# A change to a kernel

A Trainium2 kernel in raw Bass. Each change is traced through the code before it is run; then its result is given, and at the end why.

## The inputs

From the reference program:

~~~python
kernel_name = 'mk_prb_d1_jaxref_r8_66ae17'
_drawn_inputs = setup_inputs
def setup_inputs(seed: int=0):
    np.random.seed(seed)
    _w = jnp.asarray
    def _L0_attn_setup():
        import jax, jax.numpy as jnp
        import numpy as np
        HIDDEN = 256
        HEADS = 16
        HEAD_DIM = HIDDEN // HEADS
        NEG = -10000000000.0
        key = jax.random.key(seed)
        k1, k2, k3 = jax.random.split(key, 3)
        x = jax.random.normal(k1, (2, 256, HIDDEN), dtype=jnp.float32)
        w_qkv = jax.random.normal(k2, (HIDDEN, 3 * HIDDEN), dtype=jnp.float32) / np.sqrt(HIDDEN)
        w_out = jax.random.normal(k3, (HIDDEN, HIDDEN), dtype=jnp.float32) / np.sqrt(HIDDEN)
        return {'x': x, 'w_qkv': w_qkv, 'w_out': w_out}
    _L0_attn_in = _L0_attn_setup()
    def _L0_ffn_setup():
        import jax, jax.numpy as jnp
        import numpy as np
        BF16 = jnp.bfloat16
        E4M3 = jnp.float8_e4m3fn
        FEATURES = 256
        HIDDEN = 1024
        B, S = (4, 256)
        def _qdot(x, w, out_dtype=BF16):
            return jnp.dot(x.astype(E4M3), w.astype(E4M3), preferred_element_type=out_dtype)
        key = jax.random.key(seed)
        k1, k2, k3 = jax.random.split(key, 3)
        x = jax.random.normal(k1, (B, S, FEATURES), dtype=BF16)
        w_gating = jax.random.normal(k2, (2, FEATURES, HIDDEN), dtype=jnp.float32) / np.sqrt(FEATURES)
        w_linear = jax.random.normal(k3, (HIDDEN, FEATURES), dtype=jnp.float32) / np.sqrt(HIDDEN)
        return {'x': x, 'w_gating': w_gating, 'w_linear': w_linear}
    _L0_ffn_in = _L0_ffn_setup()
    _d = {'L0_attn_x': _L0_attn_in['x'], 'L0_attn_w_qkv': _L0_attn_in['w_qkv'], 'L0_attn_w_out': _L0_attn_in['w_out'], 'L0_ffn_w_gating': _L0_ffn_in['w_gating'], 'L0_ffn_w_linear': _L0_ffn_in['w_linear']}
    _x0 = _d['L0_attn_x']
    _d['L0_attn_x'] = jax.random.normal(jax.random.fold_in(jax.random.key(seed), 1), (16, 256, 256), dtype=_x0.dtype)
    del _x0
    return _d
def setup_inputs(seed=0):
    import zlib
    import numpy as np
    out = dict(_drawn_inputs(seed))
    spreads = {}
    factors = {}
    for name, (base, spread) in spreads.items():
        noise = np.random.default_rng([zlib.crc32(name.encode()), seed]).standard_normal(out[name].shape)
        drawn = base * np.exp(spread * noise) if base else spread * noise
        out[name] = jnp.asarray(drawn.astype(out[name].dtype))
    for name, factor in factors.items():
        out[name] = (out[name] * factor).astype(out[name].dtype)
    return out
~~~

## The kernel

This version passes the check below.

~~~python
from contextlib import ExitStack
import concourse.bass as bass
from concourse import mybir
F32 = mybir.dt.float32
F32R = mybir.dt.float32r
BF16 = mybir.dt.bfloat16
FP8 = mybir.dt.float8e4
ALU = mybir.AluOpType
ACT = mybir.ActivationFunctionType
AXIS_X = mybir.AxisListType.X
P = 128
EPS = 1e-5
MASKED = -1e30
def attention_ffn(nc, x, w_qkv, w_out, w_gating, w_linear, out):
    B, S, D = x.shape
    H = 16
    DH = D // H
    HID = w_linear.shape[0]
    KD = D // P
    TILES = B * S // P
    CT = 4
    C = CT * P
    CHUNKS = TILES // CT
    J = HID // P
    QT = S // P
    HG = 4
    PAIRS = H // 2
    UNITS = 6
    NB = 4
    ROW = P // 2 - 1
    WARM_UP = 30
    Q_SCALE = DH ** -0.5
    QLO, QHI, KHI, KLO = range(4)
    x_tiles = x.rearrange("b (t p) d -> p (b t) d", p=P)
    out_tiles = out.rearrange("b (t p) d -> b p t d", p=P)
    xt_store = nc.dram_tensor("xt_store", (B, P, 2 * KD, S), F32, kind="Internal").ap()
    ctx = ExitStack()
    with ctx:
        def sb(name, shape, dt):
            return ctx.enter_context(nc.sbuf_tensor(name, shape, dt))
        def sem(name):
            return ctx.enter_context(nc.semaphore(name))
        xres = sb("xres", [P, TILES, D], F32)
        stack = [sb(f"stack{i}", [P, PAIRS, 2, S], F32R) for i in range(NB)]
        arena = sb("arena", [P, UNITS, 2, 512], F32)
        wg_raw = arena[:, :, :, :].rearrange("p n e b -> p (n e b)")[:, 0:2 * KD * HID].rearrange("p (g k n) -> p g k n", g=2, k=KD)
        wl_raw = arena[:, :, :, :].rearrange("p n e b -> p (n e b)")[:, 2 * KD * HID:2 * KD * HID + J * D].rearrange("p (j n) -> p j n", j=J)
        w_raw = sb("w_raw", [P, KD, 4 * D], F32)
        wq_part = sb("wq_part", [P, 2, KD, 4 * D], F32R)
        wg8 = sb("wg8", [P, 2, KD, HID], FP8)
        wl8 = sb("wl8", [P, J, D], FP8)
        xn = sb("xn", [P, CT, D], F32)
        xt_part = sb("xt_part", [P, 2, KD, C], F32R)
        x8 = sb("x8", [P, KD, C], FP8)
        gate = sb("gate", [P, 2, C], BF16)
        act8 = sb("act8", [P, J, C], FP8)
        ffn = sb("ffn", [P, 2, 2, D], BF16)
        stats = sb("stats", [P, CT, 6], F32)
        mean_var = sb("mean_var", [P, CT, 2], F32)
        var_eps = sb("var_eps", [P, CT], F32)
        rstd = sb("rstd", [P, CT], F32)
        minus_half = sb("minus_half", [P, CT], F32)
        ident = sb("ident", [P, P], F32)
        zeros = sb("zeros", [2 * DH, S], F32)
        causal = sb("causal", [P, QT, P], BF16)
        masked = sb("masked", [P, 3, 512], BF16)
        xs = [sb(f"xs{i}", [P, 2, KD, S], F32R) for i in range(2)]
        qk_part = sb("qk_part", [P, 2, 4, S], F32R)
        v_aug = [sb(f"v_aug{i}", [P, QT, H, 2 * DH], F32) for i in range(3)]
        row_max = sb("row_max", [P, 2, QT, H], F32)
        neg_max = [sb(f"neg_max{i}", [PAIRS, S], F32R) for i in range(2)]
        qk_raw = w_raw[:, 1, :].rearrange("p (g a s) -> p g a s", g=2, a=2)
        y = [w_raw[:, 0, i * QT * D:(i + 1) * QT * D].rearrange("p (t d) -> p t d", t=QT) for i in range(2)]
        r_den = sb("r_den", [P, H], F32)
        o_by_q = xn[:, 0:2, :].rearrange("p t s -> p (t s)")
        ot_raw = xn[:, 2:4, :]
        o_norm = sb("o_norm", [P, S], F32)
        ot_part = xt_part[:, :, :, 0:S]
        ps = ctx.enter_context(nc.psum_tensor("ps", [P, 8, 512], F32))
        gate_ps, up_ps, xt_ps = [ps[:, i, :] for i in (0, 1)], [ps[:, i, :] for i in (2, 3)], [ps[:, i, :] for i in (4, 5)]
        max_ps, exp_ps, pv_ps, misc = ps[:, 0:3, :], ps[:, 3:5, :], ps[:, 5, :], ps[:, 6:8, :]
        down_ps = [misc[:, 0, :], misc[:, 1, :]]
        x0_in = [sem(f"x0_in{i}") for i in range(2)]
        x_in = [sem(f"x_in{i}") for i in range(CHUNKS - 1)]
        wg_in = [sem(f"wg_in{i}") for i in range(2)]
        wl_in, wq_in = sem("wl_in"), sem("wq_in")
        wg_cast = [sem(f"wg_cast{i}") for i in range(2)]
        wl_cast, wq_scaled, wq_hi_done, wq_split = sem("wl_cast"), sem("wq_scaled"), sem("wq_hi_done"), sem("wq_split")
        const_step, consts = sem("const_step"), sem("consts")
        stats_step, stats_done, eps_added, rstd_done, xn_done = sem("stats_step"), sem("stats_done"), sem("eps_added"), sem("rstd_done"), sem("xn_done")
        xt_ready, xt_hi, x8_done, xt_lo, xt_stored = sem("xt_ready"), sem("xt_hi"), sem("x8_done"), sem("xt_lo"), sem("xt_stored")
        gate_ready, up_ready, gelu_done, act_done = sem("gate_ready"), sem("up_ready"), sem("gelu_done"), sem("act_done")
        down_ready, ffn_done, residual_done = sem("down_ready"), sem("ffn_done"), sem("residual_done")
        xs_in = [sem(f"xs_in{i}") for i in range(2)]
        qk_ready = [sem(f"qk_ready{i}") for i in range(2)]
        qk_hi = [sem(f"qk_hi{i}") for i in range(2)]
        qk_lo = [sem(f"qk_lo{i}") for i in range(2)]
        v_ones, stack_zero, stack_ones = sem("v_ones"), sem("stack_zero"), sem("stack_ones")
        v_ready, v_done = sem("v_ready"), sem("v_done")
        stacked = [sem(f"stacked{i}") for i in range(2)]
        max_ready, max_done = sem("max_ready"), sem("max_done")
        qk_copied = [sem(f"qk_copied{i}") for i in range(2)]
        maxt_ready = [sem(f"maxt_ready{i}") for i in range(2)]
        neg_done = [sem(f"neg_done{i}") for i in range(2)]
        neg_in = [sem(f"neg_in{i}") for i in range(2)]
        exp_ready, exp_done = sem("exp_ready"), sem("exp_done")
        p_masked = [sem(f"p_masked{i}") for i in range(2)]
        pv_ready, o_by_q_done = sem("pv_ready"), sem("o_by_q_done")
        den_done, o_norm_done = sem("den_done"), sem("o_norm_done")
        ot_ready, ot_hi, ot_lo, ot_used = sem("ot_ready"), sem("ot_hi"), sem("ot_lo"), sem("ot_used")
        y_copied, y_done = sem("y_copied"), sem("y_done")
        y_stored = [sem(f"y_stored{i}") for i in range(2)]
        block = ctx.enter_context(nc.Block())
        def ffn_steps(step, project):
            for c in range(CHUNKS):
                step(c, c < CHUNKS - 1, c < CHUNKS - 2)
                if c >= CHUNKS - 3 and c < CHUNKS - 1:
                    project(c - CHUNKS + 3)
        def at(c, n):
            return isinstance(c, int) and c == n
        def by_head(w, which):
            return w.rearrange("p (g j u d) -> p g u d j", g=2, u=2, d=DH) if which < 2 else w
        def by_row(w, which):
            return w.rearrange("p (g u d j) -> p g u d j", g=2, u=2, d=DH) if which < 2 else w
        def settled(eng):
            eng.nop(nofuse=True)
        def has(b):
            return 0 <= b < B
        @block.sync
        def _(sp):
            def load_x(c, n, done):
                sp.dma_start(xres[:, c * CT:(c + n) * CT, :], x_tiles[:, c * CT:(c + n) * CT, :]).then_inc(done, 16)
            for i in range(2):
                half = slice(i * CT // 2, (i + 1) * CT // 2)
                sp.dma_start(xres[:, half, :], x_tiles[:, half, :]).then_inc(x0_in[i], 16)
            def load_wg(i):
                half = slice(i * HID // 2, (i + 1) * HID // 2)
                sp.dma_start(wg_raw[:, :, :, half].rearrange("p g k n -> p (g k) n"),
                             w_gating.rearrange("g (k p) n -> p (g k) n", p=P)[:, :, half]).then_inc(wg_in[i], 16)
            load_wg(0)
            load_x(1, 1, x_in[0])
            load_wg(1)
            sp.dma_start(wl_raw, w_linear.rearrange("(j p) n -> p j n", p=P)).then_inc(wl_in, 16)
            load_x(2, 1, x_in[1])
            load_x(3, 1, x_in[2])
            def store_xt(c):
                sp.wait_ge(xt_lo, KD * (c + 1))
                for i in range(C // S):
                    sp.dma_start(xt_store[bass.ds(c * (C // S) + i, 1)].rearrange("b p k s -> (b p) k s"),
                                 xt_part[:, :, :, i * S:(i + 1) * S].rearrange("p a k s -> p (a k) s").bitcast(F32)
                                 ).then_inc(xt_stored, 16)
            store_xt(0)
            sp.dma_start(w_raw[:, :, 0:3 * D], w_qkv.rearrange("(k p) n -> p k n", p=P)).then_inc(wq_in, 16)
            sp.dma_start(w_raw[:, :, 3 * D:4 * D], w_out.rearrange("(k p) n -> p k n", p=P)).then_inc(wq_in, 16)
            load_x(4, 1, x_in[3])
            for c in range(1, CHUNKS - 3):
                store_xt(c)
                if c + 4 < CHUNKS:
                    load_x(c + 4, 1, x_in[c + 3])
                if c == 1:
                    sp.wait_ge(v_ones, 4)
                sp.dma_start(stack[c - 1][3:P:4, :, :, :].rearrange("p j a s -> p (j a) s").bitcast(F32),
                             zeros[:, :].unsqueeze(1).broadcast_to([2 * DH, 2 * PAIRS, S])).then_inc(stack_zero, 16)
            sp.wait_ge(stack_zero, 16 * NB)
            for i in range(NB):
                sp.dma_start(stack[i][ROW:P:64, :, 1, :].bitcast(F32),
                             v_aug[0][0:2, 0, 0:PAIRS, :].rearrange("p h e -> p (h e)").unsqueeze(1).broadcast_to([2, PAIRS, S])
                             ).then_inc(stack_ones, 16)
            def load_xs(b):
                if b >= 2:
                    sp.wait_ge(v_ready, b - 1)
                if b == 2:
                    sp.wait_ge(xt_stored, 16 * (B - 4))
                if b == 3:
                    sp.wait_ge(xt_stored, 16 * B)
                sp.dma_start(xs[b % 2][:, :, :, :].rearrange("p a k s -> p (a k) s").bitcast(F32),
                             xt_store[b]).then_inc(xs_in[b % 2], 16)
            def fill_stack(b, g):
                sp.wait_ge(qk_lo[g], b + 1)
                if b >= NB:
                    sp.wait_ge(exp_ready, UNITS * (b - NB) + 3 * (g + 1))
                half = slice(4 * g, 4 * g + 4)
                for slot, parts in enumerate((slice(QHI, KLO), slice(QHI, KLO + 1, 2), slice(QLO, KLO, 2))):
                    sp.dma_start(stack[b % NB][slot:P:4, half, :, :].bitcast(F32),
                                 qk_part[:, g, parts, :].bitcast(F32)).then_inc(stacked[g], 16)
            def place_max(b, c):
                sp.wait_ge(neg_done[c], b + 1)
                sp.dma_start(stack[b % NB][ROW:P:64, 4 * c:4 * c + 4, 0, :].bitcast(F32),
                             neg_max[c][:, :].bitcast(F32)).then_inc(neg_in[c], 16)
            def store_y(b):
                sp.wait_ge(y_done, b + 1)
                sp.dma_start(out_tiles[b], y[b % 2][:, :, :]).then_inc(y_stored[b % 2], 16)
            sp.wait_ge(xt_stored, 16 * (B - 6))
            load_xs(0)
            load_xs(1)
            store_xt(CHUNKS - 3)
            for g in range(2):
                fill_stack(0, g)
            store_xt(CHUNKS - 2)
            load_xs(2)
            sp.wait_ge(stack_ones, 16 * NB)
            for g in range(2):
                fill_stack(1, g)
            store_xt(CHUNKS - 1)
            for s in range(B + 5):
                if s >= 2 and has(s):
                    fill_stack(s, 1)
                if has(s - 1):
                    place_max(s - 1, 1)
                if s >= 1 and has(s + 1):
                    fill_stack(s + 1, 0)
                if has(s + 3):
                    load_xs(s + 3)
                if has(s - 4):
                    store_y(s - 4)
                if has(s):
                    place_max(s, 0)
            for i in range(2):
                sp.wait_ge(y_stored[i], 16 * (B // 2))
        @block.gpsimd
        def _(pool):
            chain = [0]
            def link(ins):
                chain[0] += 1
                ins.then_inc(const_step, 1)
                pool.wait_ge(const_step, chain[0])
            nc.gpsimd.memset(minus_half[:], -0.5)
            nc.gpsimd.memset(ident[:], 0.0)
            link(nc.gpsimd.memset(causal[:], 0.0))
            link(nc.gpsimd.affine_select(ident[:], ident[:], pattern=[[1, P]], compare_op=ALU.not_equal, fill=1.0,
                                         base=0, channel_multiplier=-1))
            nc.gpsimd.affine_select(causal[:, 1, :], causal[:, 1, :], pattern=[[-1, P]], compare_op=ALU.is_ge,
                                    fill=MASKED, base=0, channel_multiplier=1).then_inc(consts, 1)
            def find_rstd(c):
                pool.wait_ge(stats_done, c + 1)
                settled(pool)
                nc.gpsimd.tensor_scalar(var_eps[:], mean_var[:, :, 1], EPS, None, ALU.add).then_inc(eps_added, 1)
                pool.wait_ge(eps_added, c + 1)
                nc.gpsimd.tensor_tensor(rstd[:], var_eps[:], minus_half[:], ALU.pow).then_inc(rstd_done, 1)
            find_rstd(0)
            find_rstd(1)
            def step(c, has_next, has_stats):
                if has_stats:
                    find_rstd(c + 2)
                for i in range(2):
                    pool.wait_ge(ffn_done, 2 * c + i + 1)
                    t = c * CT + 2 * i
                    nc.gpsimd.tensor_tensor(xres[:, bass.ds(t, 2), :], xres[:, bass.ds(t, 2), :], ffn[:, i],
                                            ALU.add).then_inc(residual_done, 1)
                if at(c, 1):
                    pool.wait_ge(wq_in, 32)
                    nc.gpsimd.tensor_scalar(w_raw[:, :, 0:D], w_raw[:, :, 0:D], Q_SCALE, None, ALU.mult).then_inc(wq_scaled, 1)
            nc.gpsimd.memset(zeros[:, :], 0.0).then_inc(v_ones, 1)
            nc.gpsimd.memset(v_aug[2][:, :, :, :], 1.0).then_inc(v_ones, 1)
            def split_qk(b, g):
                pool.wait_ge(qk_hi[g], b + 1)
                nc.gpsimd.tensor_tensor(qk_part[:, g, QLO:KLO + 1:3, :], qk_raw[:, g, :, :], qk_part[:, g, QHI:KLO, :].bitcast(F32),
                                        ALU.subtract).then_inc(qk_lo[g], 1)
            def first_batches(b):
                for g in range(2):
                    split_qk(b, g)
            ffn_steps(step, first_batches)
            def mask(b, n):
                pool.wait_ge(exp_done, UNITS * b + n + 1)
                width = P if n % 3 == 0 else 2 * P
                diag = arena[:, n, :, :].rearrange("p e (h q) -> p (e h) q", q=width)[:, :, 0:P]
                nc.gpsimd.affine_select(diag, diag, pattern=[[0, 1024 // width], [1, P]], compare_op=ALU.is_ge, fill=0.0,
                                        base=0, channel_multiplier=-1).then_inc(p_masked[n // 3], 1)
            def split_ot(b, c):
                pool.wait_ge(ot_hi, 2 * b + c + 1)
                nc.gpsimd.tensor_tensor(ot_part[:, 1, c, :], ot_raw[:, c, :], ot_part[:, 0, c, :].bitcast(F32),
                                        ALU.subtract).then_inc(ot_lo, 1)
            def add_x(b):
                pool.wait_ge(y_copied, b + 1)
                nc.gpsimd.tensor_tensor(y[b % 2][:, :, :], y[b % 2][:, :, :], xres[:, b * QT:(b + 1) * QT, :], ALU.add).then_inc(y_done, 1)
            for s in range(B + 5):
                if has(s - 2):
                    mask(s - 2, 5)
                if has(s - 3):
                    split_ot(s - 3, 1)
                if s >= 1 and has(s + 1):
                    split_qk(s + 1, 0)
                if has(s - 1):
                    mask(s - 1, 1)
                    mask(s - 1, 2)
                if has(s - 4):
                    add_x(s - 4)
                if s >= 1 and has(s + 1):
                    split_qk(s + 1, 1)
                if has(s - 1):
                    mask(s - 1, 3)
                    mask(s - 1, 4)
                if has(s - 2):
                    split_ot(s - 2, 0)
                if has(s):
                    mask(s, 0)
        @block.vector
        def _(dve):
            def tile(c, i):
                return xres[:, bass.ds(c * CT + i, 1), :].rearrange("p a d -> p (a d)")
            def find_stats(c, i):
                if at(c, 0) and i % 2 == 0:
                    dve.wait_ge(x0_in[i // 2], 16)
                elif i == 0:
                    dve.wait_ge(x_in[c - 1], 16)
                ins = nc.vector.bn_stats(stats[:, i, :], tile(c, i))
                if i == CT - 1:
                    ins.then_inc(stats_step, 1)
            def aggregate(c):
                dve.wait_ge(stats_step, c + 1)
                settled(dve)
                for i in range(CT):
                    last = nc.vector.bn_aggr(mean_var[:, i, :], stats[:, i, :])
                last.then_inc(stats_done, 1)
            def normalize(c, i):
                if i == 0:
                    dve.wait_ge(rstd_done, c + 1)
                    if not at(c, 0):
                        dve.wait_ge(xt_ready, KD * c)
                ins = nc.vector.tensor_scalar(xn[:, i, :], tile(c, i), mean_var[:, i, 0:1], rstd[:, i:i + 1],
                                              ALU.subtract, ALU.mult)
                if i == CT - 1:
                    ins.then_inc(xn_done, 1)
            def split_xt(c):
                for k in range(KD):
                    dve.wait_ge(xt_hi, KD * c + k + 1)
                    nc.vector.tensor_tensor(xt_part[:, 1, k, :], xt_ps[k][:], xt_part[:, 0, k, :].bitcast(F32),
                                            ALU.subtract).then_inc(xt_lo, 1)
            for i in range(2):
                nc.vector.memset(v_aug[i][:, :, :, :], 1.0).then_inc(v_ones, 1)
            for i in range(CT):
                find_stats(0, i)
            aggregate(0)
            for i in range(CT):
                normalize(0, i)
            dve.wait_ge(wg_in[0], 16)
            half = slice(0, HID // 2)
            nc.vector.tensor_copy(wg8[:, :, :, half], wg_raw[:, :, :, half], saturate=False).then_inc(wg_cast[0], 1)
            for i in range(CT):
                find_stats(1, i)
            dve.wait_ge(wg_in[1], 16)
            half = slice(HID // 2, HID)
            nc.vector.tensor_copy(wg8[:, 1, :, half], wg_raw[:, 1, :, half], saturate=False).then_inc(wg_cast[1], 1)
            aggregate(1)
            def split_wq(i):
                cols = slice(i * D, (i + 1) * D)
                dve.wait_ge(wq_hi_done, i + 1)
                for k in range(KD):
                    last = nc.vector.tensor_tensor(by_row(wq_part[:, 1, k, cols], i), by_head(w_raw[:, k, cols], i),
                                                   by_row(wq_part[:, 0, k, cols].bitcast(F32), i), ALU.subtract)
                last.then_inc(wq_split, 1)
            def step(c, has_next, has_stats):
                for j in range(J):
                    dve.wait_ge(gelu_done, J * c + j + 1)
                    dve.wait_ge(up_ready, J * c + j + 1)
                    settled(dve)
                    nc.vector.tensor_tensor(act8[:, j, :], up_ps[j % 2][:], gate[:, j % 2, :], ALU.mult, saturate=False).then_inc(act_done, 1)
                    if c == 0 and j == 0:
                        split_xt(0)
                    if has_next and j % 2 == 0:
                        normalize(c + 1, j // 2)
                if has_stats:
                    for i in range(CT):
                        find_stats(c + 2, i)
                if has_next:
                    split_xt(c + 1)
                if has_stats:
                    aggregate(c + 2)
                if 2 <= c <= 5:
                    split_wq(c - 2)
            def round_qk(b, g):
                dve.wait_ge(qk_copied[g], b + 1)
                if b >= 1:
                    dve.wait_ge(stacked[g], 48 * b)
                nc.vector.tensor_copy(qk_part[:, g, QHI:KLO, :], qk_raw[:, g, :, :]).then_inc(qk_hi[g], 1)
            def first_batches(b):
                for g in range(2):
                    round_qk(b, g)
            ffn_steps(step, first_batches)
            def find_max(b, n):
                dve.wait_ge(max_ready, UNITS * b + n + 1)
                if n == 0 and b >= 2:
                    dve.wait_ge(maxt_ready[1], b - 1)
                heads, qt = (4, 0) if n % 3 == 0 else (2, 1)
                width = 512 // heads
                j0 = n // 3 * 4 + (n % 3 - 1) * 2 if qt else n // 3 * 4
                for u in range(2):
                    place = (2 * (UNITS * b + n) + u) % 3
                    for i in range(heads):
                        col = PAIRS * (n // 3) + 4 * u + j0 % 4 + i
                        last = nc.vector.tensor_tensor_reduce(
                            masked[:, place, i * width:(i + 1) * width], max_ps[:, place, i * width:(i + 1) * width],
                            causal[:, 1 - qt:2, :].rearrange("p a k -> p (a k)"), 1.0, -3e38,
                            ALU.add, ALU.max, row_max[:, b % 2, qt, col:col + 1])
                    last.then_inc(max_done, 1)
            def o_to_rows(b, c):
                dve.wait_ge(pv_ready, 2 * b + c + 1)
                nc.vector.transpose(o_by_q, pv_ps).then_inc(o_by_q_done, 1)
            def normalize_o(b, c):
                done = 2 * b + c + 1
                o = o_by_q.rearrange("p (k e) -> p k e", e=2 * DH)
                dve.wait_ge(o_by_q_done, done)
                nc.vector.reciprocal(r_den[:, :], o[:, :, DH]).then_inc(den_done, 1)
                dve.wait_ge(den_done, done)
                nc.vector.tensor_tensor(o_norm[:, :].rearrange("p (k u d) -> p u k d", u=2, d=DH),
                                        o.rearrange("p (u k) e -> p u k e", u=2)[:, :, :, 0:DH],
                                        r_den[:, :].rearrange("p (u k) -> p u k", u=2).unsqueeze(3).broadcast_to([P, 2, S // 32, DH]),
                                        ALU.mult).then_inc(o_norm_done, 1)
                dve.wait_ge(o_norm_done, done)
                if b >= 1:
                    dve.wait_ge(ot_lo, done - 2)
                nc.vector.transpose(ot_raw[:, c, :], o_norm[:, :]).then_inc(ot_ready, 1)
            for s in range(B + 3):
                if has(s - 1):
                    find_max(s - 1, 5)
                if s >= 1 and has(s + 1):
                    round_qk(s + 1, 0)
                if has(s - 2):
                    o_to_rows(s - 2, 0)
                if has(s):
                    find_max(s, 0)
                    find_max(s, 1)
                if has(s - 2):
                    normalize_o(s - 2, 0)
                if has(s):
                    find_max(s, 2)
                if has(s - 2):
                    o_to_rows(s - 2, 1)
                if s >= 1 and has(s + 1):
                    round_qk(s + 1, 1)
                if has(s):
                    find_max(s, 3)
                    find_max(s, 4)
                if has(s - 2):
                    normalize_o(s - 2, 1)
        @block.scalar
        def _(act):
            def evacuate_xt(c):
                for k in range(KD):
                    act.wait_ge(xt_ready, KD * c + k + 1)
                    settled(act)
                    nc.scalar.copy(x8[:, k, :], xt_ps[k][:], saturate=False).then_inc(x8_done, 1)
                if c >= 1:
                    act.wait_ge(xt_stored, 16 * (C // S) * c)
                for k in range(KD):
                    nc.scalar.copy(xt_part[:, 0, k, :], xt_ps[k][:]).then_inc(xt_hi, 1)
            evacuate_xt(0)
            def step(c, has_next, has_stats):
                for j in range(J):
                    act.wait_ge(gate_ready, J * c + j + 1)
                    if j >= 2:
                        act.wait_ge(act_done, J * c + j - 1)
                    nc.scalar.activation(gate[:, j % 2, :], gate_ps[j % 2][:], ACT.Gelu_apprx_tanh).then_inc(gelu_done, 1)
                    if at(c, 0) and j == 1:
                        half = slice(HID // 2, HID)
                        act.wait_ge(wg_in[1], 16)
                        nc.scalar.copy(wg8[:, 0, :, half], wg_raw[:, 0, :, half], saturate=False).then_inc(wg_cast[1], 1)
                    if at(c, 0) and j >= J // 2:
                        rows = slice(2 * j - J, 2 * j - J + 2)
                        act.wait_ge(wl_in, 16)
                        nc.scalar.copy(wl8[:, rows, :], wl_raw[:, rows, :], saturate=False).then_inc(wl_cast, 1)
                    if 2 <= c <= 5 and j == 4:
                        if c == 2:
                            act.wait_ge(wq_scaled, 1)
                        cols = slice((c - 2) * D, (c - 1) * D)
                        for k in range(KD):
                            last = nc.scalar.copy(by_row(wq_part[:, 0, k, cols], c - 2), by_head(w_raw[:, k, cols], c - 2))
                        last.then_inc(wq_hi_done, 1)
                if has_next:
                    evacuate_xt(c + 1)
                for i in range(2):
                    act.wait_ge(down_ready, 2 * c + i + 1)
                    if c >= 1:
                        act.wait_ge(residual_done, 2 * c + i - 1)
                    nc.scalar.copy(ffn[:, i], down_ps[i].rearrange("p (t d) -> p t d", t=2)).then_inc(ffn_done, 1)
            def copy_qk(b, g):
                act.wait_ge(qk_ready[g], b + 1)
                if b >= 1:
                    act.wait_ge(qk_lo[g], b)
                nc.scalar.copy(qk_raw[:, g, :, :], misc[:, 1, :].rearrange("p (a s) -> p a s", a=2)).then_inc(qk_copied[g], 1)
            def evacuate_v(b):
                act.wait_ge(v_ready, b + 1)
                if b < 3:
                    act.wait_ge(v_ones, 3)
                else:
                    act.wait_ge(pv_ready, 2 * (b - 2))
                nc.scalar.copy(v_aug[b % 3][:, :, :, 0:DH], misc[:, 0, :].rearrange("p (t h d) -> p t h d", t=QT, h=H)).then_inc(v_done, 1)
            def negate_max(b, c):
                act.wait_ge(maxt_ready[c], b + 1)
                if b >= 1:
                    act.wait_ge(neg_in[c], 16 * b)
                nc.scalar.mul(neg_max[c][:, :], misc[0:PAIRS, 1 - c, 0:S], -1.0).then_inc(neg_done[c], 1)
            def exponent(b, n):
                act.wait_ge(exp_ready, UNITS * b + n + 1)
                if b >= 1 and n % 3 == 0:
                    act.wait_ge(pv_ready, 2 * (b - 1) + n // 3 + 1)
                nc.scalar.activation(arena[:, n, :, :], exp_ps, ACT.Exp).then_inc(exp_done, 1)
            def round_ot(b, c):
                act.wait_ge(ot_ready, 2 * b + c + 1)
                if b == 0:
                    act.wait_ge(xt_stored, 16 * B)
                else:
                    act.wait_ge(ot_used, 2 * b + c - 1)
                nc.scalar.copy(ot_part[:, 0, c, :], ot_raw[:, c, :]).then_inc(ot_hi, 1)
            def copy_y(b):
                act.wait_ge(ot_used, 2 * b + 2)
                if b >= 2:
                    act.wait_ge(y_stored[b % 2], 16 * (b // 2))
                nc.scalar.copy(y[b % 2][:, :, :], misc[:, 0, :].rearrange("p (t d) -> p t d", t=QT)).then_inc(y_copied, 1)
            def first_batches(b):
                copy_qk(b, 0)
                if b == 0:
                    evacuate_v(0)
                copy_qk(b, 1)
            ffn_steps(step, first_batches)
            for s in range(B + 4):
                if has(s - 1):
                    negate_max(s - 1, 1)
                    exponent(s - 1, 1)
                if has(s - 3):
                    round_ot(s - 3, 1)
                if s >= 1 and has(s + 1):
                    copy_qk(s + 1, 1)
                if has(s - 1):
                    exponent(s - 1, 2)
                if has(s + 1):
                    evacuate_v(s + 1)
                if has(s - 1):
                    exponent(s - 1, 3)
                if has(s):
                    negate_max(s, 0)
                if has(s - 2):
                    round_ot(s - 2, 0)
                if has(s - 1):
                    exponent(s - 1, 4)
                if has(s - 1):
                    exponent(s - 1, 5)
                if has(s - 3):
                    copy_y(s - 3)
                if has(s + 2):
                    copy_qk(s + 2, 0)
                if has(s):
                    exponent(s, 0)
        @block.tensor
        def _(pe):
            def transpose_x(c):
                pe.wait_ge(xn_done, c + 1)
                for k in range(KD):
                    if c >= 1:
                        pe.wait_ge(xt_lo, KD * (c - 1) + k + 1)
                    for i in range(CT):
                        last = nc.tensor.transpose(xt_ps[k][:, i * P:(i + 1) * P], xn[:, i, k * P:(k + 1) * P], ident[:])
                    last.then_inc(xt_ready, 1)
            pe.wait_ge(consts, 1)
            def keep_warm(n):
                for i in range(n):
                    nc.tensor.transpose(gate_ps[1][:, 0:P], ident[:], ident[:])
            keep_warm(WARM_UP)
            transpose_x(0)
            keep_warm(12)
            pe.wait_ge(wg_cast[0], 1)
            def step(c, has_next, has_stats):
                started = c >= 1
                pe.wait_ge(x8_done, KD * (c + 1))
                for j in range(J):
                    if not started and j == J // 2:
                        pe.wait_ge(wg_cast[1], 2)
                    if started or j >= 2:
                        pe.wait_ge(gelu_done, J * c + j - 1)
                        settled(pe)
                    for k in range(KD):
                        last = nc.tensor.matmul(gate_ps[j % 2][:], wg8[:, 0, k, j * P:(j + 1) * P], x8[:, k, :],
                                                start=(k == 0), stop=(k == KD - 1))
                    last.then_inc(gate_ready, 1)
                    if started or j >= 2:
                        pe.wait_ge(act_done, J * c + j - 1)
                        settled(pe)
                    for k in range(KD):
                        last = nc.tensor.matmul(up_ps[j % 2][:], wg8[:, 1, k, j * P:(j + 1) * P], x8[:, k, :],
                                                start=(k == 0), stop=(k == KD - 1))
                    last.then_inc(up_ready, 1)
                if has_next:
                    transpose_x(c + 1)
                if not started:
                    pe.wait_ge(wl_cast, J // 2)
                for i in range(2):
                    if c >= CHUNKS - 2:
                        pe.wait_ge(*((qk_copied[1], c - CHUNKS + 3) if i == 1 else (v_done, 1) if c == CHUNKS - 2 else (ffn_done, 2 * c - 1)))
                    elif started:
                        pe.wait_ge(ffn_done, 2 * (c - 1) + i + 1)
                        settled(pe)
                    for t in range(2):
                        for j in range(J):
                            tok = (2 * i + t) * P
                            if i == t == 0 and j in (0, J - 1):
                                pe.wait_ge(act_done, J * c + (J - 1 if j == 0 else J))
                                settled(pe)
                            last = nc.tensor.matmul(down_ps[i][:, t * D:(t + 1) * D], act8[:, j, tok:tok + P], wl8[:, j, :],
                                                    start=(j == 0), stop=(j == J - 1))
                    last.then_inc(down_ready, 1)
            TERMS = [(a, z, kt) for a, z in ((0, 0), (0, 1), (1, 0)) for kt in range(KD)]
            def project_qk(b, u):
                if u == 0:
                    pe.wait_ge(xs_in[b % 2], 16 * (b // 2 + 1))
                for s in range(2):
                    col = s * D + u * P
                    for i, (a, z, kt) in enumerate(TERMS):
                        last = nc.tensor.matmul(misc[:, 1, s * S:(s + 1) * S], wq_part[:, a, kt, col:col + P],
                                                xs[b % 2][:, z, kt, :], start=(i == 0), stop=(i == len(TERMS) - 1))
                last.then_inc(qk_ready[u], 1)
            def project_v(b):
                for t in range(QT):
                    for i, (a, z, kt) in enumerate(TERMS):
                        last = nc.tensor.matmul(misc[:, 0, t * D:(t + 1) * D], xs[b % 2][:, z, kt, t * P:(t + 1) * P],
                                                wq_part[:, a, kt, 2 * D:3 * D], start=(i == 0), stop=(i == len(TERMS) - 1))
                last.then_inc(v_ready, 1)
            def first_batches(b):
                if b == 0:
                    pe.wait_ge(wq_split, 4)
                pe.wait_ge(ffn_done, 2 * (CHUNKS - 2 + b))
                project_qk(b, 0)
                if b == 0:
                    project_v(0)
                pe.wait_ge(qk_copied[0], b + 1)
                project_qk(b, 1)
            ffn_steps(step, first_batches)
            def max_scores(b, n):
                unit = UNITS * b + n
                st = stack[b % NB]
                if n % 3 == 0:
                    pe.wait_ge(stacked[n // 3], 48 * (b + 1))
                if 2 * unit - 1 >= 1:
                    pe.wait_ge(max_done, 2 * unit - 1)
                heads, qt = (4, 0) if n % 3 == 0 else (2, 1)
                width = 512 // heads
                j0 = n // 3 * 4 + (n % 3 - 1) * 2 if qt else n // 3 * 4
                for i in range(heads):
                    for u in range(2):
                        rows = slice(64 * u, 64 * u + ROW)
                        last = nc.tensor.matmul(max_ps[:, (2 * unit + u) % 3, i * width:(i + 1) * width],
                                                st[rows, j0 + i, 0, qt * P:(qt + 1) * P], st[rows, j0 + i, 1, 0:width],
                                                start=True, stop=True)
                last.then_inc(max_ready, 1)
            def exp_scores(b, n):
                unit = UNITS * b + n
                st = stack[b % NB]
                if n % 3 == 0:
                    pe.wait_ge(neg_in[n // 3], 16 * (b + 1))
                if unit >= 1:
                    pe.wait_ge(exp_done, unit)
                heads, kt = (4, 1) if n % 3 == 0 else (2, 0)
                width = 512 // heads
                j0 = n // 3 * 4 if kt else n // 3 * 4 + (n % 3 - 1) * 2
                for i in range(heads):
                    for u in range(2):
                        rows = slice(64 * u, 64 * u + ROW + 1)
                        last = nc.tensor.matmul(exp_ps[:, u, i * width:(i + 1) * width],
                                                st[rows, j0 + i, 1, kt * P:(kt + 1) * P], st[rows, j0 + i, 0, kt * P:S],
                                                start=True, stop=True)
                last.then_inc(exp_ready, 1)
            def times_v(b, c):
                va = v_aug[b % 3]
                pe.wait_ge(p_masked[c], 3 * (b + 1))
                if c == 0:
                    pe.wait_ge(v_done, b + 1)
                if 2 * b + c >= 1:
                    pe.wait_ge(o_by_q_done, 2 * b + c)
                for u in range(2):
                    for kt in range(QT):
                        for i in range(HG):
                            if kt == 0:
                                cols = arena[:, 3 * c + 1 + i // 2, u, i % 2 * S:(i % 2 + 1) * S]
                            else:
                                cols = arena[:, 3 * c, u, i * P:(i + 1) * P]
                            last = nc.tensor.matmul(pv_ps[32 * i:32 * i + 32, u * S + kt * P:(u + 1) * S],
                                                    va[:, kt, 2 * (HG * c + i) + u, :], cols,
                                                    start=(kt == 0), stop=(kt == QT - 1), tile_position=(0, 32 * i),
                                                    skip_group_check=True)
                last.then_inc(pv_ready, 1)
            def transpose_max(b, c):
                pe.wait_ge(max_done, 2 * UNITS * b + UNITS * (c + 1))
                for t in range(QT):
                    last = nc.tensor.transpose(misc[0:PAIRS, 1 - c, t * P:(t + 1) * P],
                                               row_max[:, b % 2, t, PAIRS * c:PAIRS * (c + 1)], ident[:])
                last.then_inc(maxt_ready[c], 1)
            def project_out(b, c):
                pe.wait_ge(ot_lo, 2 * b + c + 1)
                for t in range(QT):
                    for i, (a, z) in enumerate(((0, 0), (0, 1), (1, 0))):
                        last = nc.tensor.matmul(misc[:, 0, t * D:(t + 1) * D], ot_part[:, z, c, t * P:(t + 1) * P],
                                                wq_part[:, a, c, 3 * D:4 * D], start=(c == t == i == 0), stop=(c == 1 and i == 2),
                                                skip_group_check=True)
                last.then_inc(ot_used, 1)
            pe.wait_ge(act_done, J * CHUNKS)
            for s in range(B + 4):
                if has(s - 1):
                    exp_scores(s - 1, 0)
                if has(s):
                    max_scores(s, 0)
                if has(s - 1):
                    pe.wait_ge(*((y_copied, s - 3) if s >= 4 else (v_done, s + 1)))
                    transpose_max(s - 1, 1)
                if s >= 1 and has(s + 1):
                    pe.wait_ge(qk_copied[0], s + 2)
                    project_qk(s + 1, 1)
                if has(s):
                    max_scores(s, 1)
                if has(s - 1):
                    exp_scores(s - 1, 1)
                if has(s + 1):
                    pe.wait_ge(*((neg_done[1], s) if s >= 1 else (ffn_done, 2 * CHUNKS - 1)))
                    project_v(s + 1)
                if has(s - 1):
                    exp_scores(s - 1, 2)
                if has(s):
                    max_scores(s, 2)
                if has(s - 2):
                    times_v(s - 2, 1)
                if has(s - 1):
                    exp_scores(s - 1, 3)
                if has(s):
                    max_scores(s, 3)
                    pe.wait_ge(*((qk_copied[1], min(s + 2, B)) if s >= 1 else (ffn_done, 2 * CHUNKS)))
                    transpose_max(s, 0)
                if has(s - 3):
                    pe.wait_ge(*((v_done, s + 2) if has(s + 1) else (neg_done[1], s) if has(s - 1) else (y_copied, s - 3)))
                    project_out(s - 3, 0)
                if has(s - 1):
                    exp_scores(s - 1, 4)
                if has(s):
                    max_scores(s, 4)
                if has(s - 3):
                    project_out(s - 3, 1)
                if has(s + 2):
                    pe.wait_ge(neg_done[0], s + 1)
                    project_qk(s + 2, 0)
                if has(s - 1):
                    exp_scores(s - 1, 5)
                if has(s):
                    max_scores(s, 5)
                if has(s - 1):
                    times_v(s - 1, 0)
_INS = ["L0_attn_x", "L0_attn_w_qkv", "L0_attn_w_out", "L0_ffn_w_gating", "L0_ffn_w_linear"]
_OUTS = [((16, 256, 256), "float32")]
def kernel(**inputs):
    import numpy as _np
    import concourse.bacc as _bacc
    from concourse import mybir as _mybir
    from concourse.bass_utils import run_bass_kernel_spmd as _run
    nc = _bacc.Bacc("TRN2", target_bir_lowering=False, num_devices=1)
    arrays, args = {}, []
    for name in _INS:
        a = _np.ascontiguousarray(inputs[name])
        arrays[f"in_{name}_dram"] = a
        args.append(nc.dram_tensor(f"in_{name}_dram", a.shape, _mybir.dt.from_np(a.dtype), kind="ExternalInput").ap())
    for i, (shape, dtype) in enumerate(_OUTS):
        dt = _mybir.dt.from_np(_np.dtype(dtype))
        args.append(nc.dram_tensor(f"out_{i}_dram", shape, dt, kind="ExternalOutput").ap())
    attention_ffn(nc, *args)
    r = _run(nc, [arrays], core_ids=[0])
    got = tuple(r.results[0][f"out_{i}_dram"] for i in range(len(_OUTS)))
    return got[0]
~~~

## The check

Each version is built for the chip and then run in the instruction-level simulator with its race detector on. The run must end, and the outputs must be finite and agree with the reference within bounds. A version can fail by a data race, a semaphore race, a deadlock, NaN or inf, wrong values, a read of memory that it has not written, or a refusal by the build. The simulator fills memory that was never written with NaN and refuses most reads of bytes that still belong to an earlier tile.

## Change 1, to the kernel above

~~~diff
--- before.py
+++ after.py
@@ -61,9 +61,9 @@
         rstd = sb("rstd", [P, CT], F32)
         minus_half = sb("minus_half", [P, CT], F32)
         ident = sb("ident", [P, P], F32)
-        zeros = sb("zeros", [2 * DH, S], F32)
-        causal = sb("causal", [P, QT, P], BF16)
-        masked = sb("masked", [P, 3, 512], BF16)
+        spare = sb("spare", [2 * DH, 2, S], F32)
+        pick = sb("pick", [P, 2, P], BF16)
+        above = sb("above", [P, P // 2], BF16)
         xs = [sb(f"xs{i}", [P, 2, KD, S], F32R) for i in range(2)]
         qk_part = sb("qk_part", [P, 2, 4, S], F32R)
         v_aug = [sb(f"v_aug{i}", [P, QT, H, 2 * DH], F32) for i in range(3)]
@@ -95,7 +95,7 @@
         qk_ready = [sem(f"qk_ready{i}") for i in range(2)]
         qk_hi = [sem(f"qk_hi{i}") for i in range(2)]
         qk_lo = [sem(f"qk_lo{i}") for i in range(2)]
-        v_ones, stack_zero, stack_ones = sem("v_ones"), sem("stack_zero"), sem("stack_ones")
+        v_ones, spare_made, stack_spare = sem("v_ones"), sem("spare_made"), sem("stack_spare")
         v_ready, v_done = sem("v_ready"), sem("v_done")
         stacked = [sem(f"stacked{i}") for i in range(2)]
         max_ready, max_done = sem("max_ready"), sem("max_done")
@@ -158,14 +158,10 @@
                 if c + 4 < CHUNKS:
                     load_x(c + 4, 1, x_in[c + 3])
                 if c == 1:
-                    sp.wait_ge(v_ones, 4)
-                sp.dma_start(stack[c - 1][3:P:4, :, :, :].rearrange("p j a s -> p (j a) s").bitcast(F32),
-                             zeros[:, :].unsqueeze(1).broadcast_to([2 * DH, 2 * PAIRS, S])).then_inc(stack_zero, 16)
-            sp.wait_ge(stack_zero, 16 * NB)
-            for i in range(NB):
-                sp.dma_start(stack[i][ROW:P:64, :, 1, :].bitcast(F32),
-                             v_aug[0][0:2, 0, 0:PAIRS, :].rearrange("p h e -> p (h e)").unsqueeze(1).broadcast_to([2, PAIRS, S])
-                             ).then_inc(stack_ones, 16)
+                    sp.wait_ge(spare_made, 1)
+                sp.dma_start(stack[c - 1][3:P:4, :, :, :].rearrange("p j a s -> p j (a s)").bitcast(F32),
+                             spare[:, :, :].rearrange("p a s -> p (a s)").unsqueeze(1).broadcast_to([2 * DH, PAIRS, 2 * S])
+                             ).then_inc(stack_spare, 16)
             def load_xs(b):
                 if b >= 2:
                     sp.wait_ge(v_ready, b - 1)
@@ -198,7 +194,7 @@
                 fill_stack(0, g)
             store_xt(CHUNKS - 2)
             load_xs(2)
-            sp.wait_ge(stack_ones, 16 * NB)
+            sp.wait_ge(stack_spare, 16 * NB)
             for g in range(2):
                 fill_stack(1, g)
             store_xt(CHUNKS - 1)
@@ -226,11 +222,10 @@
                 pool.wait_ge(const_step, chain[0])
             nc.gpsimd.memset(minus_half[:], -0.5)
             nc.gpsimd.memset(ident[:], 0.0)
-            link(nc.gpsimd.memset(causal[:], 0.0))
-            link(nc.gpsimd.affine_select(ident[:], ident[:], pattern=[[1, P]], compare_op=ALU.not_equal, fill=1.0,
-                                         base=0, channel_multiplier=-1))
-            nc.gpsimd.affine_select(causal[:, 1, :], causal[:, 1, :], pattern=[[-1, P]], compare_op=ALU.is_ge,
-                                    fill=MASKED, base=0, channel_multiplier=1).then_inc(consts, 1)
+            nc.gpsimd.memset(above[:], 0.0)
+            link(nc.gpsimd.memset(pick[:], 0.0))
+            nc.gpsimd.affine_select(ident[:], ident[:], pattern=[[1, P]], compare_op=ALU.not_equal, fill=1.0,
+                                    base=0, channel_multiplier=-1).then_inc(consts, 1)
             def find_rstd(c):
                 pool.wait_ge(stats_done, c + 1)
                 settled(pool)
@@ -250,8 +245,29 @@
                 if at(c, 1):
                     pool.wait_ge(wq_in, 32)
                     nc.gpsimd.tensor_scalar(w_raw[:, :, 0:D], w_raw[:, :, 0:D], Q_SCALE, None, ALU.mult).then_inc(wq_scaled, 1)
-            nc.gpsimd.memset(zeros[:, :], 0.0).then_inc(v_ones, 1)
-            nc.gpsimd.memset(v_aug[2][:, :, :, :], 1.0).then_inc(v_ones, 1)
+            def make_masks():
+                for i in range(2):
+                    for half in range(2):
+                        part = pick[:, i, 64 * i:64 * i + 64]
+                        link(nc.gpsimd.affine_select(part, part, pattern=[[1, 64]], compare_op=ALU.not_equal, fill=1.0,
+                                                     base=64 * half, channel_multiplier=-1))
+                for half in range(2):
+                    part = above[64 * half:64 * half + 64, :]
+                    last = nc.gpsimd.affine_select(part, part, pattern=[[-1, 64]], compare_op=ALU.is_ge,
+                                                   fill=MASKED, base=0, channel_multiplier=1)
+                    link(last)
+                nc.gpsimd.memset(v_aug[2][:, :, :, :], 1.0).then_inc(v_ones, 1)
+                link(nc.gpsimd.memset(spare[:, :, :], 0.0))
+                for u in range(2):
+                    for row, side, first, many, value in ((0, 0, 0, 64, MASKED), (0, 1, 64, 64, 1.0), (1, 0, P, 64, MASKED),
+                                                          (1, 1, P + 64, 64, 1.0), (DH - 1, 1, 0, S, 1.0)):
+                        part = spare[:, side, first:first + many]
+                        last = nc.gpsimd.affine_select(part, part, pattern=[[0, many]], compare_op=ALU.not_equal, fill=value,
+                                                       base=-(DH * u + row), channel_multiplier=1)
+                        if u == 0 or row < DH - 1:
+                            link(last)
+                last.then_inc(spare_made, 1)
+            make_masks()
             def split_qk(b, g):
                 pool.wait_ge(qk_hi[g], b + 1)
                 nc.gpsimd.tensor_tensor(qk_part[:, g, QLO:KLO + 1:3, :], qk_raw[:, g, :, :], qk_part[:, g, QHI:KLO, :].bitcast(F32),
@@ -386,13 +402,10 @@
                 j0 = n // 3 * 4 + (n % 3 - 1) * 2 if qt else n // 3 * 4
                 for u in range(2):
                     place = (2 * (UNITS * b + n) + u) % 3
-                    for i in range(heads):
-                        col = PAIRS * (n // 3) + 4 * u + j0 % 4 + i
-                        last = nc.vector.tensor_tensor_reduce(
-                            masked[:, place, i * width:(i + 1) * width], max_ps[:, place, i * width:(i + 1) * width],
-                            causal[:, 1 - qt:2, :].rearrange("p a k -> p (a k)"), 1.0, -3e38,
-                            ALU.add, ALU.max, row_max[:, b % 2, qt, col:col + 1])
-                    last.then_inc(max_done, 1)
+                    col = PAIRS * (n // 3) + 4 * u + j0 % 4
+                    nc.vector.tensor_reduce(row_max[:, b % 2, qt, col:col + heads],
+                                            max_ps[:, place, :].rearrange("p (h k) -> p h k", k=width),
+                                            axis=AXIS_X, op=ALU.max).then_inc(max_done, 1)
             def o_to_rows(b, c):
                 dve.wait_ge(pv_ready, 2 * b + c + 1)
                 nc.vector.transpose(o_by_q, pv_ps).then_inc(o_by_q_done, 1)
@@ -627,19 +640,26 @@
             def max_scores(b, n):
                 unit = UNITS * b + n
                 st = stack[b % NB]
-                if n % 3 == 0:
-                    pe.wait_ge(stacked[n // 3], 48 * (b + 1))
-                if 2 * unit - 1 >= 1:
-                    pe.wait_ge(max_done, 2 * unit - 1)
                 heads, qt = (4, 0) if n % 3 == 0 else (2, 1)
                 width = 512 // heads
                 j0 = n // 3 * 4 + (n % 3 - 1) * 2 if qt else n // 3 * 4
+                if 2 * unit - 1 >= 1:
+                    pe.wait_ge(max_done, 2 * unit - 1)
+                for i in range(2):
+                    for u in range(2):
+                        rows = slice(64 * u, 64 * u + 64)
+                        first = width - P + 64 * i
+                        nc.tensor.matmul(max_ps[:, (2 * unit + u) % 3, :].rearrange("p (h k) -> p h k", k=width)[:, :, first:first + 64],
+                                         pick[rows, i, :], above[rows, :].unsqueeze(1).broadcast_to([64, heads, 64]),
+                                         start=(i == 0), stop=False, skip_group_check=True)
+                if n % 3 == 0:
+                    pe.wait_ge(stacked[n // 3], 48 * (b + 1))
                 for i in range(heads):
                     for u in range(2):
                         rows = slice(64 * u, 64 * u + ROW)
                         last = nc.tensor.matmul(max_ps[:, (2 * unit + u) % 3, i * width:(i + 1) * width],
                                                 st[rows, j0 + i, 0, qt * P:(qt + 1) * P], st[rows, j0 + i, 1, 0:width],
-                                                start=True, stop=True)
+                                                start=False, stop=(i == heads - 1), skip_group_check=True)
                 last.then_inc(max_ready, 1)
             def exp_scores(b, n):
                 unit = UNITS * b + n
@@ -692,6 +712,7 @@
                                                 skip_group_check=True)
                 last.then_inc(ot_used, 1)
             pe.wait_ge(act_done, J * CHUNKS)
+            pe.wait_ge(spare_made, 1)
             for s in range(B + 4):
                 if has(s - 1):
                     exp_scores(s - 1, 0)
~~~

### Trace

1. Hunks in order.
 - Buffers: `zeros`, `causal`, `masked` go; `spare` [32,2,256] F32, `pick` [128,2,128] BF16, `above` [128,64] BF16 arrive.
 - Semaphores: `stack_zero`, `stack_ones` go; `spare_made`, `stack_spare` arrive.
 - SP loop c=1..4: one DMA per stack writes rows 3,7,..,127, both sides, from `spare`; `wait_ge(stack_zero, 16 * NB)` and the ones DMAs go.
 - SP later: the `stack_ones` wait becomes `sp.wait_ge(stack_spare, 16 * NB)`.
 - Pool constants: `above` and `pick` memsets; `consts` moves to the `ident` select.
 - Pool `make_masks`: selects on `pick`, `above`, `spare`; memset of `v_aug[2]`.
 - DVE `find_max`: a `tensor_reduce` per PSUM bank.
 - PE `max_scores`: mask matmuls into banks 0 to 2, waits reordered, scores with `start=False`.
 - PE: `wait_ge(spare_made, 1)`.

2. Sizes. B=16, S=256, TILES=32, CHUNKS=8, J=8. Per partition the old buffers take 1024+512+3072 bytes and the new ones 2048+512+128, so space shrinks.

3. Pool chain. `link(memset(pick))` makes `const_step` 1. In `make_masks` the `pick` selects bring 2 to 5, `above` 6 and 7, the `spare` memset 8, u=0 brings 9 to 13, and u=1 brings 14 to 17. The last select has `u == 1` and `row == DH - 1`, so it is unlinked and carries `spare_made`. Is the unlinked `memset(above[:], 0.0)` complete before its select? Each Q7 core takes instructions in turn, and value 1 needs every core to finish the later `pick` memset. It is complete. `ident` and `minus_half` are covered by the same wait.

4. `v_ones`. DVE gives two increments and Pool's `v_aug[2]` memset gives the third. `act.wait_ge(v_ones, 3)` now needs all three. The SP reader of `v_aug[0]` is gone, so its wait of 4 has no remaining purpose.

5. Mask values. `pick[r, i, q]` is 1 where q = 64i + r mod 64, in both partition halves. `above` holds MASKED where x > r. The matmul places that triangle at queries 64i.. and keys first+x, with first = 0 or 64 for width 128 and 128 or 192 for width 256. The remaining rectangle, queries 0..63 by keys 64..127, comes from `spare` row 0: side 0 MASKED times side 1 1.0. Row 1 does queries 128..191 by keys 192..255. With spare row 16u+r at stack row 3+4(16u+r), these are stack rows 3, 7 and 67, 71. Row 15 gives rows 63 and 127 ones on side 1, as the old ones DMA did. If the select counted absolute partitions for `above[64:128]`, the maximum would merely include some future keys; the later select on `arena` still zeroes those probabilities. Product magnitudes are 1e30, finite in fp32.

6. `exp_scores` also reads rows 3 and 7. It subtracts 1e30 only for keys above the query, giving exp = 0 there. No inf arises, and the Pool mask overwrites the same places with 0.

7. PSUM bits. Is a column ever added onto stale data? For each u, i=0 has `start=True`, clearing the bank's bits across all four quadrants, then sets heads × 64 columns. i=1 finds clear bits and overwrites. Scores add on mask columns and overwrite columns 0..127 when width is 256. That matches the PSUM page's first-matmul idiom in the Trainium skill. Each bank sees one row tile in a unit: rows 0..63 for u=0, 64..127 for u=1.

8. Bank reuse. Unit 0 uses banks 0 and 1 after `act_done` 64, whose DVE waits include `gelu_done`. Unit 1 uses banks 2 and 0 after `max_done` 1; unit 95 uses 190%3=1 and 2 after 189, covering users 187 and 188. The masks come after this wait, so moving `stacked` below them opens nothing in PSUM. `tensor_reduce` reads one PSUM tensor of [128, heads, width] and writes `heads` adjacent maxima. Two `max_done` increments per unit remain.

9. SP DMA shapes. The destination is [32, 8, 512] and the source [32, 512] broadcast to the same shape. `wait_ge(spare_made, 1)` at c=1 depends on Pool after `find_rstd(1)`, whose inputs SP issued earlier, so no cycle forms.

10. Who orders the spare rows before their first reader? For stack[0], the DMA is issued at c=1 and signals only `stack_spare`. Old SP code waited on `stack_zero` 64 before any `fill_stack`. Now SP runs `load_xs(0)`, `load_xs(1)`, `store_xt(5)`, `fill_stack(0, 0)`, `fill_stack(0, 1)`, `store_xt(6)`, `load_xs(2)`, and only then waits for `stack_spare` 64.
 PE for b=0 reads `st[rows, ...]` with rows 0..62 and 64..126, which include partitions 3, 7, 67, 71. Its waits are `act_done` 64, `spare_made` 1 and `stacked[0]` 48. `spare_made` covers the source buffer, not the copy. `stacked[0]` 48 comes from DMAs to rows 0, 1, 2 mod 4, issued before the SP wait.

11. Is there an indirect path? `xt_stored` 160 counts x transposes only. The last ACT chunk waits for `xt_stored` 224, met by stores 0 to 6, all issued before the `stack_spare` wait. `round_qk(1, g)` waits for `stacked[g]` 48, again batch 0. `load_xs(2)` is also before it. `store_xt(7)` and `fill_stack(1, g)` come after it, but nothing PE needs for unit 0 requires them. For b=1, `stacked` 96 does imply the wait.

12. Does queue order close it? The DMA page of the Trainium skill says completion is not FIFO per issuing engine and only a DMA's own full completion semaphore shows that its data landed. Being issued long before helps timing but supplies no ordering. For `place_max`, SP has passed the `stack_spare` wait, so that write and every `exp_scores` read are ordered.

13. Weighing. Arithmetic, bits, masks, counts and shapes close. One gap remains: the spare-row DMA into stack[0] against PE's `max_scores(0, n)`. Timing would likely give correct values, but an ordering-based detector should report it. The forecast is a data race at batch 0, with the residual doubt being how the detector treats DMAs of one queue.

Verdict before the run: it fails with a data race (chance of passing: 24 in 100).

### Result

The version passed the check. It also gave the right result on a Trainium2 chip.

## Why change 1 passed

A near version failed with a data race:

~~~text
RaceCondition: Serialization hazard (Pool instruction with Q7 core 4 reading SBUF partitions 64-79 then Pool instruction with Q7 core 0 reading SBUF partitions 64-79): the earlier instruction is Pool instruction #14 and engine Pool is only synchronized with Pool instructions through #13 when the current instruction issues; two Q7 cores both reading, or both writing, the same 16 SBUF partitions at the same time can corrupt data and hang the Pool engine (seen on trn2 hardware). Make the Pool engine wait for the earlier instruction's completion before it issues the current one.
Earlier instruction:
[cut]
~~~

From that version to this one (the hunks that bear on the fault; 3 others are left out):

~~~diff
--- before.py
+++ after.py
@@ -247,13 +247,15 @@
                     nc.gpsimd.tensor_scalar(w_raw[:, :, 0:D], w_raw[:, :, 0:D], Q_SCALE, None, ALU.mult).then_inc(wq_scaled, 1)
             def make_masks():
+                for i in range(2):
+                    for half in range(2):
+                        part = pick[:, i, 64 * i:64 * i + 64]
+                        link(nc.gpsimd.affine_select(part, part, pattern=[[1, 64]], compare_op=ALU.not_equal, fill=1.0,
+                                                     base=64 * half, channel_multiplier=-1))
                 for half in range(2):
-                    rows = slice(64 * half, 64 * half + 64)
-                    nc.gpsimd.affine_select(above[rows, :], above[rows, :], pattern=[[-1, 64]], compare_op=ALU.is_ge,
-                                            fill=MASKED, base=0, channel_multiplier=1)
-                    for i in range(2):
-                        last = nc.gpsimd.affine_select(pick[rows, i, 64 * i:64 * i + 64], pick[rows, i, 64 * i:64 * i + 64],
-                                                       pattern=[[1, 64]], compare_op=ALU.not_equal, fill=1.0, base=0,
-                                                       channel_multiplier=-1)
-                last.then_inc(mask_made, 1)
+                    part = above[64 * half:64 * half + 64, :]
+                    last = nc.gpsimd.affine_select(part, part, pattern=[[-1, 64]], compare_op=ALU.is_ge,
+                                                   fill=MASKED, base=0, channel_multiplier=1)
+                    link(last)
+                nc.gpsimd.memset(v_aug[2][:, :, :, :], 1.0).then_inc(v_ones, 1)
                 link(nc.gpsimd.memset(spare[:, :, :], 0.0))
                 for u in range(2):
~~~

The easiest place to break is Pool's half-partition work. The deciding rule comes from the message: two Q7 cores reading the same 16 SBUF partitions need a completion wait between them. The message puts core 0 on partitions 64-79, so cores count from the operand's start partition: in a select on `above[64:128]` core 0 serves partitions 64-79. In a full-height operand core 4 serves them.

In the near version the `above` and `pick` selects in `make_masks` were unlinked and followed `find_rstd(1)`. The earlier instruction #14 is likely the full-height `tensor_tensor(rstd[:], ...)`: the `eps_added` wait covers only what precedes it. The first-half selects use cores 0 to 3, and no wait held back core 0 of a second-half select.

Here each `pick` select spans all partitions, with `base=64 * half`, and is linked. Its completion on every core also puts the `pow` behind it. `link(last)` after each `above` select separates the start-64 select from its neighbours, the following `v_aug[2]` memset included.

The spare rows reach PE in order too. By the DMA page, a semaphore increment lands after every earlier write of its SDMA engine. The spare, `load_xs` and `fill_stack` transfers each divide over 16 engines, so a full `xs_in[0]` or `stacked[0]` implies the earlier spare writes landed.

The trace in hindsight. Step 12 went wrong: "only a DMA's own full completion semaphore shows that its data landed". The page's warning concerns a later k = 1 transfer. Here the outer dims are 32 and 32 for spare, 128 and 128 for `load_xs`, and 32 and 128 for `fill_stack`, so k = 16 throughout, and the page's strongly ordered increment covers all earlier writes on each engine. Nobody computed k. All four spare DMAs are issued before `load_xs(0)`, and PE waits on `xs_in[0]` and `stacked[0]`. Steps 10, 11 and 13 carry the same false gap.

No step asked which Q7 core serves partitions 64-79 in `part = above[64 * half:64 * half + 64, :]` against its full-height neighbours. Step 3 counted the links correctly up to 17 but used them only for data order. Step 5 considered the start partition only for mask values.

To carry over. When a Pool operand starts at a nonzero partition, map its Q7 cores from that start and check for a completion wait against the full-height instructions on both sides. Before calling an earlier DMA on the same queue unordered, compute k for it and for the later DMA whose full semaphore is awaited.
